# A change to a kernel

A Trainium2 kernel in Tile for eight cores. Each change is traced through the code before it is run; then its result is given, and at the end why.

## The inputs

From the reference program:

~~~python
kernel_name = 'mk_macaron_d1_jaxref_r8_ac37a9'
_drawn_inputs = setup_float32
def setup_float32(seed: int=0):
    np.random.seed(seed)
    _w = jnp.asarray
    def _L0_attn_setup():
        import jax, jax.numpy as jnp
        import numpy as np
        D_MODEL = 128
        NUM_HEADS = 16
        D_K = D_MODEL // NUM_HEADS
        BATCH, SEQ = (2, 256)
        key = jax.random.key(0)
        k = jax.random.split(key, 5)
        std = np.sqrt(2.0 / (D_MODEL + D_MODEL)).astype(np.float32)
        return {'x': jax.random.normal(k[0], (BATCH, SEQ, D_MODEL), dtype=jnp.float32), 'WQ': jax.random.normal(k[1], (D_MODEL, D_MODEL), dtype=jnp.float32) * std, 'WK': jax.random.normal(k[2], (D_MODEL, D_MODEL), dtype=jnp.float32) * std, 'WV': jax.random.normal(k[3], (D_MODEL, D_MODEL), dtype=jnp.float32) * std, 'WO': jax.random.normal(k[4], (D_MODEL, D_MODEL), dtype=jnp.float32) * std}
    _L0_attn_in = _L0_attn_setup()
    def _L0_ffn_setup():
        import jax, jax.numpy as jnp
        import numpy as np
        B, T, D, H, E, TOPK = (2, 256, 128, 256, 8, 2)
        key = jax.random.key(0)
        ks = jax.random.split(key, 5)
        s_in = 1.0 / np.sqrt(D)
        s_hid = 1.0 / np.sqrt(H)
        return {'x': jax.random.normal(ks[0], (B, T, D), dtype=jnp.float32), 'gate_w': jax.random.normal(ks[1], (E, D), dtype=jnp.float32) * s_in, 'w1': jax.random.normal(ks[2], (E, H, D), dtype=jnp.float32) * s_in, 'w2': jax.random.normal(ks[3], (E, D, H), dtype=jnp.float32) * s_hid, 'w3': jax.random.normal(ks[4], (E, H, D), dtype=jnp.float32) * s_in}
    _L0_ffn_in = _L0_ffn_setup()
    _d = {'L0_attn_x': _L0_attn_in['x'], 'L0_attn_WQ': _L0_attn_in['WQ'], 'L0_attn_WK': _L0_attn_in['WK'], 'L0_attn_WV': _L0_attn_in['WV'], 'L0_attn_WO': _L0_attn_in['WO'], 'L0_ffn_gate_w': _L0_ffn_in['gate_w'], 'L0_ffn_w1': _L0_ffn_in['w1'], 'L0_ffn_w2': _L0_ffn_in['w2'], 'L0_ffn_w3': _L0_ffn_in['w3']}
    _x0 = _d['L0_attn_x']
    _d['L0_attn_x'] = jax.random.normal(jax.random.fold_in(jax.random.key(0), 1), (16, 256, 128), dtype=_x0.dtype)
    del _x0
    return _d
def setup_float32(seed=0):
    import zlib
    import numpy as np
    out = dict(_drawn_inputs(seed))
    spreads = {}
    factors = {}
    for name, (base, spread) in spreads.items():
        noise = np.random.default_rng([zlib.crc32(name.encode()), seed]).standard_normal(out[name].shape)
        drawn = base * np.exp(spread * noise) if base else spread * noise
        out[name] = jnp.asarray(drawn.astype(out[name].dtype))
    for name, factor in factors.items():
        out[name] = (out[name] * factor).astype(out[name].dtype)
    return out
def setup_inputs():
    return {k: jnp.asarray(v).astype(jnp.bfloat16) for k, v in setup_float32(0).items()}
~~~

## The kernel

This version passes the check below.

~~~python
import contextlib
import numpy as np
import concourse.bass as bass
import concourse.tile as tile
from concourse import mybir
BF = mybir.dt.bfloat16
F32 = mybir.dt.float32
I32 = mybir.dt.int32
ALU = mybir.AluOpType
ACT = mybir.ActivationFunctionType
AX = mybir.AxisListType
EPS = 1e-5
E = 8
D = 128
BOUND = 60.0 * np.sqrt(8.0)
def input_shard_spec():
    return {"L0_attn_x": (("core_a", "core_b", "hbm"), None, None)}
def kernel(tc, ins, outs):
    nc = tc.nc
    x_in, out = ins["L0_attn_x"], outs[0]
    with contextlib.ExitStack() as st:
        P = st.enter_context(tc.sbuf_pool(name="P", bufs=1))
        W = st.enter_context(tc.sbuf_pool(name="W", bufs=2))
        PS = st.enter_context(tc.psum_pool(name="PS", bufs=1))
        def mm(out_, lhsT, rhs, start=True, stop=True, **k):
            nc.tensor.matmul(out_, lhsT, rhs, start=start, stop=stop, skip_group_check=True, **k)
        def m_tile(shape, dt=F32, name="m"):
            return PS.tile(shape, dt, name=name, tag="m", bufs=2)
        def h_tile(shape, name="hh"):
            return PS.tile(shape, F32, name=name, tag="h", bufs=4)
        nc.scalar.preload_act_table(ACT.Silu)
        x_bf = P.tile([128, 4, D], BF, name="x_bf")
        for s in range(2):
            nc.sync.dma_start(
                out=x_bf[:, 2 * s : 2 * s + 2, :], in_=x_in[s, :, :].rearrange("(t p) d -> p t d", p=128)
            )
        gn = P.tile([8, D], BF, name="gn")
        nc.scalar.dma_start(out=gn[:], in_=ins["L0_ffn_gate_w"][:, :])
        w1n = P.tile([128, E, 2, D], BF, name="w1n")
        w3n = P.tile([128, E, 2, D], BF, name="w3n")
        w2n = P.tile([128, E, 256], BF, name="w2n")
        chunks = ((0, 2), (2, 4), (4, 8))
        for i, (a, b) in enumerate(chunks):
            (nc.scalar if i == 0 else nc.sync).dma_start(
                out=w1n[:, a:b, :, :], in_=ins["L0_ffn_w1"][a:b, :, :].rearrange("e (p c) d -> p e c d", c=2)
            )
            nc.sync.dma_start(
                out=w3n[:, a:b, :, :], in_=ins["L0_ffn_w3"][a:b, :, :].rearrange("e (p c) d -> p e c d", c=2)
            )
            nc.sync.dma_start(out=w2n[:, a:b, :], in_=ins["L0_ffn_w2"][a:b, :, :].rearrange("e d h -> d e h"))
        wa = P.tile([128, 4, D], BF, name="wa")
        for i, n in enumerate(("WQ", "WK", "WV", "WO")):
            nc.sync.dma_start(out=wa[:, i, :], in_=ins["L0_attn_" + n][:, :])
        wz = P.tile([128, 512], BF, name="wz")
        nc.vector.memset(wz[:], 0.0)
        ones = P.tile([128, 128], BF, name="ones")
        nc.gpsimd.memset(ones[:], 1.0)
        ident = P.tile([128, 128], BF, name="ident")
        nc.gpsimd.affine_select(
            out=ident[:], in_=ones[:], compare_op=ALU.is_equal, fill=0.0, base=0, pattern=[[-1, 128]], channel_multiplier=1
        )
        mhalf = P.tile([128, 2], F32, name="mhalf")
        nc.gpsimd.memset(mhalf[:], -0.5)
        tie = P.tile([128, 2, E], F32, name="tie")
        for e in range(E):
            nc.gpsimd.memset(tie[:, :, e : e + 1], -1e-6 * e)
        cmask = P.tile([128, 128], BF, name="cmask")
        nc.gpsimd.affine_select(
            out=cmask[:], in_=ones[:], compare_op=ALU.is_ge, fill=0.0, base=0, pattern=[[1, 128]], channel_multiplier=-1
        )
        hm16 = P.tile([128, 16], F32, name="hm16")
        nc.gpsimd.memset(hm16[:], 1.0)
        nc.gpsimd.affine_select(
            out=hm16[:], in_=hm16[:], compare_op=ALU.is_ge, fill=0.0, base=0, pattern=[[-8, 16]], channel_multiplier=1
        )
        nc.gpsimd.affine_select(
            out=hm16[:], in_=hm16[:], compare_op=ALU.is_ge, fill=0.0, base=7, pattern=[[8, 16]], channel_multiplier=-1
        )
        hm4 = P.tile([128, 4], F32, name="hm4")
        nc.vector.reduce_max(out=hm4[:], in_=hm16[:].rearrange("p (g j) -> p j g", j=4), axis=AX.X)
        w1T = P.tile([128, 16, 128], BF, name="w1T")
        w3T = P.tile([128, 16, 128], BF, name="w3T")
        w2T = P.tile([128, 16, 128], BF, name="w2T")
        gT = P.tile([128, 8], BF, name="gT")
        done = set()
        def vcopy(out_, in_):
            nc.vector.tensor_copy(out=out_, in_=in_)
        def acopy(out_, in_):
            nc.scalar.copy(out_, in_)
        def weights(a, b, engines):
            for (src, dst), cp in zip(((w1n, w1T), (w3n, w3T), (w2n, w2T)), engines):
                pt = PS.tile([128, 2 * (b - a), 128], BF, name="pt", tag="y", bufs=2)
                for e in range(a, b):
                    for c in range(2):
                        blk = src[:, e, c::2] if src is w2n else src[:, e, c, :]
                        nc.tensor.transpose(pt[:, 2 * (e - a) + c, :], blk, ident[:])
                cp(dst[:, 2 * a : 2 * b, :], pt[:])
                yield
            for e in range(a, b):
                done.add(("w", e))
        def gate_weights():
            gtp = m_tile([128, 8], BF, name="gtp")
            nc.tensor.transpose(gtp[:], gn[:], ident[0:8, 0:8])
            vcopy(gT[:], gtp[:])
        def norm_T(xt, res, tag, cp):
            st6 = W.tile([128, 2, 6], F32, name="st6")
            mv = W.tile([128, 2, 2], F32, name="mv")
            rs = W.tile([128, 2], F32, name="rs")
            ve = W.tile([128, 2], F32, name="ve")
            xn = W.tile([128, 2, D], BF, name="xn" + tag)
            for t in range(2):
                nc.vector.bn_stats(out=st6[:, t, :], in_=xt(t))
            for t in range(2):
                nc.vector.bn_aggr(out=mv[:, t, :], in_=st6[:, t, :])
            nc.vector.tensor_scalar_add(out=ve[:], in0=mv[:, :, 1], scalar1=EPS)
            nc.gpsimd.tensor_tensor(out=rs[:], in0=ve[:], in1=mhalf[:], op=ALU.pow)
            yield
            for t in range(2):
                nc.vector.tensor_scalar(
                    out=xn[:, t, :], in0=xt(t), scalar1=mv[:, t, 0:1], scalar2=rs[:, t : t + 1],
                    op0=ALU.subtract, op1=ALU.mult,
                )
            yield
            pt = m_tile([128, 2, 128], BF, name="ptx")
            for t in range(2):
                nc.tensor.transpose(pt[:, t, :], xn[:, t, :], ident[:])
            xnT = W.tile([128, 256], BF, name="xnT" + tag)
            cp(xnT[:], pt[:].rearrange("p t q -> p (t q)"))
            res += [xn, xnT]
            yield
        xs_of, nT_of = {}, {}
        def prep(f, s, xt, cp):
            res = []
            yield from norm_T(xt, res, "f", vcopy)
            xn, xnT = res
            nT_of[f, s] = xnT
            done.add(("n", f, s))
            lp = m_tile([128, 2, E], name="lp")
            for t in range(2):
                mm(lp[:, t, :], xnT[:, t * 128 : (t + 1) * 128], gT[:])
            L = W.tile([128, 2, E], F32, name="L")
            nc.vector.tensor_tensor(out=L[:], in0=lp[:], in1=tie[:], op=ALU.add)
            M = W.tile([128, 2, 8], F32, name="M")
            for t in range(2):
                nc.vector.max(out=M[:, t, :], in_=L[:, t, :])
            dm = W.tile([128, 2], F32, name="dm")
            nc.vector.tensor_tensor(out=dm[:], in0=M[:, :, 0], in1=M[:, :, 1], op=ALU.subtract)
            yield
            th = W.tile([128, 2], F32, name="th")
            nc.scalar.activation(th[:], dm[:], ACT.Tanh, scale=0.5)
            a = W.tile([128, 2, E], F32, name="a")
            b = W.tile([128, 2, E], F32, name="b")
            q = W.tile([128, 2], F32, name="q")
            bc = lambda ap: ap.unsqueeze(2).to_broadcast([128, 2, E])
            nc.vector.tensor_tensor(out=a[:], in0=L[:], in1=bc(M[:, :, 0]), op=ALU.is_ge)
            nc.vector.tensor_tensor(out=b[:], in0=L[:], in1=bc(M[:, :, 1]), op=ALU.is_ge)
            yield
            nc.vector.tensor_scalar(out=q[:], in0=th[:], scalar1=-0.25, scalar2=0.25, op0=ALU.mult, op1=ALU.add)
            nc.vector.tensor_tensor(out=a[:], in0=a[:], in1=bc(th[:]), op=ALU.mult)
            nc.vector.scalar_tensor_tensor(out=a[:], in0=a[:], scalar=0.5, in1=bc(q[:]), op0=ALU.mult, op1=ALU.add)
            c = W.tile([128, 2, E], F32, name="c")
            nc.vector.tensor_tensor(out=c[:], in0=a[:], in1=b[:], op=ALU.mult)
            dg = W.tile([128, 2, E, 128], BF, name="dg")
            xs = W.tile([128, E, 2, 128], BF, name="xs")
            xs_of[f, s] = xs
            for e2 in range(4):
                es = slice(2 * e2, 2 * e2 + 2)
                nc.gpsimd.affine_select(
                    out=dg[:, :, es, :], in_=c[:, :, es].unsqueeze(3).to_broadcast([128, 2, 2, 128]),
                    compare_op=ALU.is_equal, fill=0.0, base=0,
                    pattern=[[0, 2], [0, 2], [-1, 128]], channel_multiplier=1,
                )
            yield
            for e2 in range(4):
                cb = m_tile([128, 2, 2, 128], name="cb")
                for t in range(2):
                    mm(cb[:, :, t, :], xn[:, t, :], dg[:, t, 2 * e2 : 2 * e2 + 2, :])
                cp(xs[:, 2 * e2 : 2 * e2 + 2, :, :], cb[:])
                done.add((f, s, e2))
                yield
        def step(sides, n=1):
            for _ in range(n):
                while sides:
                    try:
                        next(sides[0])
                        break
                    except StopIteration:
                        sides.pop(0)
        def need(sides, key):
            while key not in done:
                assert sides, key
                step(sides)
        def ffn(f, sides, rate, finish):
            y_of, late = {}, []
            def second(s, e, u):
                for c in range(2):
                    for t in range(2):
                        mm(
                            y_of[s][:, t, :], u[:, c, t * 128 : (t + 1) * 128], w2T[:, e * 2 + c, :],
                            start=(e == 0 and c == 0 and t == 0), stop=(e == E - 1 and c == 1 and t == 1),
                        )
                if e == E - 1:
                    finish(s, y_of[s])
            units = [(s, e) for s in range(2) for e in range(E)]
            sl_of = {}
            def gated(s, e):
                need(sides, (f, s, e // 2))
                h3 = h_tile([128, 2, 256], "h3")
                for c in range(2):
                    mm(h3[:, c, :], w3T[:, e * 2 + c, :], xs_of[f, s][:, e, :, :])
                u = W.tile([128, 2, 256], BF, name="u", bufs=4)
                nc.vector.tensor_tensor(out=u[:], in0=h3[:], in1=sl_of.pop((s, e))[:], op=ALU.mult)
                late.append((s, e, u))
            for i, (s, e) in enumerate(units):
                if e == 0:
                    y_of[s] = PS.tile([128, 2, D], F32, name="y", tag="y", bufs=2)
                need(sides, ("w", e))
                need(sides, ("n", f, s))
                h1 = h_tile([128, 2, 256], "h1")
                for c in range(2):
                    mm(h1[:, c, :], w1T[:, e * 2 + c, :], nT_of[f, s][:])
                sl = W.tile([128, 2, 256], BF, name="sl", bufs=3)
                nc.scalar.activation(sl[:], h1[:], ACT.Silu)
                sl_of[s, e] = sl
                if i:
                    gated(*units[i - 1])
                if len(late) > 1:
                    second(*late.pop(0))
                step(sides, rate)
            gated(*units[-1])
            while late:
                second(*late.pop(0))
        bnd = P.tile([128, 2, 2], F32, name="bnd")
        at_of, in_of = {}, {}
        def qkv(s, xt):
            res = []
            yield from norm_T(xt, res, "a", vcopy)
            xT = res[1]
            qk = m_tile([128, 2, 256], name="qk")
            mm(qk[:, 0, :], wa[:, 0, :], xT[:])
            mm(qk[:, 1, :], wa[:, 1, :], xT[:])
            qkT = W.tile([128, 2, 256], BF, name="qkT")
            vcopy(qkT[:], qk[:])
            yield
            qe = W.tile([128, 4, 256], BF, name="qe")
            for j in range(4):
                nc.vector.tensor_scalar_mul(out=qe[:, j, :], in0=qkT[:, 0, :], scalar1=hm4[:, j : j + 1])
            v = m_tile([128, 2, D], name="v")
            for t in range(2):
                mm(v[:, t, :], xT[:, t * 128 : (t + 1) * 128], wa[:, 2, :])
            yield
            va = W.tile([128, 2, 16, 9], BF, name="va")
            nc.gpsimd.memset(va[:, :, :, 8:9], 1.0)
            vcopy(va[:, :, :, 0:8], v[:].rearrange("p t (h d) -> p t h d", d=8))
            nc.vector.tensor_reduce(
                out=bnd[:, s, :], in_=qkT[:], axis=AX.X, op=ALU.max, apply_absolute_value=True
            )
            in_of[s] = qkT, qe, va
            done.add(("qkv", s))
            yield
        sc = float(1.0 / np.sqrt(8.0))
        def attend(s, sides, rate):
            qkT, qe, va = in_of[s]
            p0 = W.tile([128, 4, 2, 2, 256], BF, name="p0")
            p1 = W.tile([128, 4, 4, 128], BF, name="p1")
            def causal(ap):
                nc.gpsimd.affine_select(
                    out=ap, in_=ap, compare_op=ALU.is_ge, fill=0.0, base=0,
                    pattern=[[0, ap.shape[1]], [0, ap.shape[2]], [1, 128]], channel_multiplier=-1,
                )
            for g2 in range(0, 4, 2):
                for i in range(2):
                    for g in (g2, g2 + 1):
                        gs = slice(32 * g, 32 * g + 32)
                        s0 = h_tile([128, 2, 256], "s0")
                        mm(s0[:], qkT[gs, 1, 0:128], qe[gs, 2 * i : 2 * i + 2, :], tile_position=(32 * g, 0))
                        nc.scalar.activation(p0[:, g, i, :, :], s0[:], ACT.Exp, scale=sc)
                    causal(p0[:, g2 : g2 + 2, i, :, 0:128])
                    step(sides, rate)
                for g in (g2, g2 + 1):
                    gs = slice(32 * g, 32 * g + 32)
                    s1 = h_tile([128, 4, 128], "s1")
                    mm(s1[:], qkT[gs, 1, 128:256], qe[gs, :, 128:256], tile_position=(32 * g, 0))
                    nc.scalar.activation(p1[:, g, :, :], s1[:], ACT.Exp, scale=sc)
                causal(p1[:, g2 : g2 + 2, :, :])
                step(sides, rate)
            in_of[s] = p0, p1, va
        def after(s):
            p0, p1, va = in_of[s]
            o = PS.tile([128, 2, 16, 9], F32, name="o", tag="y", bufs=2)
            for h in range(16):
                g, j = h // 4, h % 4
                mm(o[:, 0, h, :], p0[:, g, j // 2, j % 2, 0:128], va[:, 0, h, :], start=(h == 0), stop=False)
                mm(o[:, 1, h, :], p0[:, g, j // 2, j % 2, 128:256], va[:, 0, h, :], start=False, stop=False)
                mm(o[:, 1, h, :], p1[:, g, j, :], va[:, 1, h, :], start=False, stop=(h == 15))
            rd = W.tile([128, 2, 16], F32, name="rd")
            nc.vector.reciprocal(out=rd[:], in_=o[:, :, :, 8])
            at = W.tile([128, 2, 16, 8], BF, name="at")
            nc.vector.tensor_tensor(
                out=at[:], in0=o[:, :, :, 0:8], in1=rd[:].unsqueeze(3).to_broadcast([128, 2, 16, 8]), op=ALU.mult
            )
            yield
            pt = m_tile([128, 2, 128], BF, name="pta")
            for t in range(2):
                nc.tensor.transpose(pt[:, t, :], at[:, t, :, :].rearrange("p h d -> p (h d)"), ident[:])
            aT = W.tile([128, 256], BF, name="aT")
            vcopy(aT[:], pt[:].rearrange("p t q -> p (t q)"))
            yield
            z = m_tile([128, 2, D], name="z")
            for t in range(2):
                mm(z[:, t, :], aT[:, t * 128 : (t + 1) * 128], wa[:, 3, :])
            resid(x2, z, x1, s)
            yield
        x1 = P.tile([128, 4, D], F32, name="x1")
        x2 = P.tile([128, 4, D], F32, name="x2")
        x3 = P.tile([128, 4, D], BF, name="x3")
        def resid(dst, ps, src, s):
            nc.vector.tensor_tensor(
                out=dst[:, 2 * s : 2 * s + 2, :], in0=ps[:], in1=src[:, 2 * s : 2 * s + 2, :], op=ALU.add
            )
        def rows(x, s):
            return lambda t: x[:, 2 * s + t, :]
        EN = mybir.EngineType
        every = P.tile([128, 2, 8, 256], BF, name="every")
        with tc.manual_schedule(engines={EN.PE}):
            warm = PS.tile([128, 512], F32, name="warm", tag="y", bufs=2)
            for _ in range(5):
                mm(warm[:], wz[:, 0:128], wz[:])
            gate_weights()
            first = [prep(1, 0, rows(x_bf, 0), acopy)]
            wts = [weights(0, 2, (vcopy, acopy, vcopy)), weights(2, 4, (acopy, vcopy, acopy))]
            step(first, 3)
            for _ in range(7):
                step(wts)
                step(first)
            need(first, (1, 0, 3))
            sides = wts + [weights(4, 8, (vcopy, acopy, vcopy)), prep(1, 1, rows(x_bf, 1), acopy)]
            def fin1(s, y):
                resid(x1, y, x_bf, s)
                sides.append(qkv(s, rows(x1, s)))
            ffn(1, sides, 2, fin1)
            need(sides, ("qkv", 0))
            attend(0, sides, 1)
            need(sides, ("qkv", 1))
            sides += [after(0), prep(2, 0, rows(x2, 0), vcopy)]
            attend(1, sides, 2)
            need(sides, (2, 0, 0))
            sides += [after(1), prep(2, 1, rows(x2, 1), acopy)]
            with tc.collective(
                replica_groups=[list(range(8))], shared_outs=[every[:, 0, :, :], every[:, 1, :, :]], sems=2
            ) as cc:
                def fin2(s, y):
                    resid(x3, y, x2, s)
                    cc.remote_dma_broadcast_einops(
                        every[:, s, :, :], x3[:, 2 * s : 2 * s + 2, :].rearrange("p t d -> p (t d)"),
                        remote_sem=cc.sems[s], repeat="R p f -> S p R f",
                    )
                ffn(2, sides, 2, fin2)
                for s in range(2):
                    cc.wait_inc(cc.sems[s], 16, acquire=[every[:, s, :, :]])
                    for t in range(2):
                        nc.sync.dma_start(
                            out=out.rearrange("(r s) (t p) d -> s t p r d", r=8, p=128)[s, t],
                            in_=every[:, s, :, t * 128 : (t + 1) * 128],
                        )
~~~

## The check

Each version is built for the chip and then run in the instruction-level simulator with its race detector on. The run must end, and the outputs must be finite and agree with the reference within bounds. A version can fail by a data race, a semaphore race, a deadlock, NaN or inf, wrong values, a read of memory that it has not written, or a refusal by the build. The simulator fills memory that was never written with NaN and refuses most reads of bytes that still belong to an earlier tile. Tile gives a tile its slot at its first write; tiles of one tag take their slots in the order in which the code first writes them, while other ready work may be reordered; a deadlock over slots is found when the kernel is built.

## Change 1, to the kernel above

~~~diff
--- before.py
+++ after.py
@@ -59,25 +59,27 @@
         nc.gpsimd.affine_select(
             out=ident[:], in_=ones[:], compare_op=ALU.is_equal, fill=0.0, base=0, pattern=[[-1, 128]], channel_multiplier=1
         )
-        mhalf = P.tile([128, 2], F32, name="mhalf")
-        nc.gpsimd.memset(mhalf[:], -0.5)
-        tie = P.tile([128, 2, E], F32, name="tie")
+        tie = P.tile([1, 2, E], BF, name="tie")
         for e in range(E):
-            nc.gpsimd.memset(tie[:, :, e : e + 1], -1e-6 * e)
+            nc.vector.memset(tie[:, :, e : e + 1], -1e-6 * e)
         cmask = P.tile([128, 128], BF, name="cmask")
-        nc.gpsimd.affine_select(
-            out=cmask[:], in_=ones[:], compare_op=ALU.is_ge, fill=0.0, base=0, pattern=[[1, 128]], channel_multiplier=-1
-        )
         hm16 = P.tile([128, 16], F32, name="hm16")
-        nc.gpsimd.memset(hm16[:], 1.0)
-        nc.gpsimd.affine_select(
-            out=hm16[:], in_=hm16[:], compare_op=ALU.is_ge, fill=0.0, base=0, pattern=[[-8, 16]], channel_multiplier=1
-        )
-        nc.gpsimd.affine_select(
-            out=hm16[:], in_=hm16[:], compare_op=ALU.is_ge, fill=0.0, base=7, pattern=[[8, 16]], channel_multiplier=-1
-        )
         hm4 = P.tile([128, 4], F32, name="hm4")
-        nc.vector.reduce_max(out=hm4[:], in_=hm16[:].rearrange("p (g j) -> p j g", j=4), axis=AX.X)
+        def late_consts():
+            nc.gpsimd.affine_select(
+                out=cmask[:], in_=ones[:], compare_op=ALU.is_ge, fill=0.0, base=0, pattern=[[1, 128]],
+                channel_multiplier=-1,
+            )
+            nc.gpsimd.memset(hm16[:], 1.0)
+            nc.gpsimd.affine_select(
+                out=hm16[:], in_=hm16[:], compare_op=ALU.is_ge, fill=0.0, base=0, pattern=[[-8, 16]],
+                channel_multiplier=1,
+            )
+            nc.gpsimd.affine_select(
+                out=hm16[:], in_=hm16[:], compare_op=ALU.is_ge, fill=0.0, base=7, pattern=[[8, 16]],
+                channel_multiplier=-1,
+            )
+            nc.vector.reduce_max(out=hm4[:], in_=hm16[:].rearrange("p (g j) -> p j g", j=4), axis=AX.X)
         w1T = P.tile([128, 16, 128], BF, name="w1T")
         w3T = P.tile([128, 16, 128], BF, name="w3T")
         w2T = P.tile([128, 16, 128], BF, name="w2T")
@@ -106,14 +108,14 @@
             st6 = W.tile([128, 2, 6], F32, name="st6")
             mv = W.tile([128, 2, 2], F32, name="mv")
             rs = W.tile([128, 2], F32, name="rs")
-            ve = W.tile([128, 2], F32, name="ve")
             xn = W.tile([128, 2, D], BF, name="xn" + tag)
             for t in range(2):
                 nc.vector.bn_stats(out=st6[:, t, :], in_=xt(t))
             for t in range(2):
                 nc.vector.bn_aggr(out=mv[:, t, :], in_=st6[:, t, :])
-            nc.vector.tensor_scalar_add(out=ve[:], in0=mv[:, :, 1], scalar1=EPS)
-            nc.gpsimd.tensor_tensor(out=rs[:], in0=ve[:], in1=mhalf[:], op=ALU.pow)
+            nc.gpsimd.tensor_scalar(
+                out=rs[:], in0=mv[:, :, 1], scalar1=EPS, scalar2=-0.5, op0=ALU.add, op1=ALU.pow
+            )
             yield
             for t in range(2):
                 nc.vector.tensor_scalar(
@@ -137,29 +139,29 @@
             done.add(("n", f, s))
             lp = m_tile([128, 2, E], name="lp")
             for t in range(2):
-                mm(lp[:, t, :], xnT[:, t * 128 : (t + 1) * 128], gT[:])
-            L = W.tile([128, 2, E], F32, name="L")
-            nc.vector.tensor_tensor(out=L[:], in0=lp[:], in1=tie[:], op=ALU.add)
+                mm(lp[:, t, :], xnT[:, t * 128 : (t + 1) * 128], gT[:], start=(t == 0), stop=False)
+            mm(lp[:], ones[0:1, :], tie[0:1, :, :], start=False)
             M = W.tile([128, 2, 8], F32, name="M")
             for t in range(2):
-                nc.vector.max(out=M[:, t, :], in_=L[:, t, :])
-            dm = W.tile([128, 2], F32, name="dm")
-            nc.vector.tensor_tensor(out=dm[:], in0=M[:, :, 0], in1=M[:, :, 1], op=ALU.subtract)
-            yield
-            th = W.tile([128, 2], F32, name="th")
-            nc.scalar.activation(th[:], dm[:], ACT.Tanh, scale=0.5)
-            a = W.tile([128, 2, E], F32, name="a")
-            b = W.tile([128, 2, E], F32, name="b")
-            q = W.tile([128, 2], F32, name="q")
+                nc.vector.max(out=M[:, t, :], in_=lp[:, t, :])
+            yield
             bc = lambda ap: ap.unsqueeze(2).to_broadcast([128, 2, E])
-            nc.vector.tensor_tensor(out=a[:], in0=L[:], in1=bc(M[:, :, 0]), op=ALU.is_ge)
-            nc.vector.tensor_tensor(out=b[:], in0=L[:], in1=bc(M[:, :, 1]), op=ALU.is_ge)
-            yield
-            nc.vector.tensor_scalar(out=q[:], in0=th[:], scalar1=-0.25, scalar2=0.25, op0=ALU.mult, op1=ALU.add)
-            nc.vector.tensor_tensor(out=a[:], in0=a[:], in1=bc(th[:]), op=ALU.mult)
-            nc.vector.scalar_tensor_tensor(out=a[:], in0=a[:], scalar=0.5, in1=bc(q[:]), op0=ALU.mult, op1=ALU.add)
+            sm = W.tile([128, 2], F32, name="sm")
+            z = W.tile([128, 2, E], F32, name="zg")
+            th = W.tile([128, 2, E], F32, name="th")
+            keep = W.tile([128, 2, E], F32, name="keep")
             c = W.tile([128, 2, E], F32, name="c")
-            nc.vector.tensor_tensor(out=c[:], in0=a[:], in1=b[:], op=ALU.mult)
+            nc.vector.tensor_tensor(out=sm[:], in0=M[:, :, 0], in1=M[:, :, 1], op=ALU.add)
+            nc.vector.scalar_tensor_tensor(
+                out=z[:], in0=lp[:], scalar=2.0, in1=bc(sm[:]), op0=ALU.mult, op1=ALU.subtract
+            )
+            nc.vector.tensor_tensor(out=keep[:], in0=lp[:], in1=bc(M[:, :, 1]), op=ALU.is_ge)
+            nc.gpsimd.tensor_scalar_mul(out=keep[:], in0=keep[:], scalar1=0.25)
+            nc.scalar.activation(th[:], z[:], ACT.Tanh, scale=0.5)
+            yield
+            nc.vector.scalar_tensor_tensor(
+                out=c[:], in0=th[:], scalar=1.0, in1=keep[:], op0=ALU.add, op1=ALU.mult
+            )
             dg = W.tile([128, 2, E, 128], BF, name="dg")
             xs = W.tile([128, E, 2, 128], BF, name="xs")
             xs_of[f, s] = xs
@@ -240,7 +242,7 @@
             mm(qk[:, 0, :], wa[:, 0, :], xT[:])
             mm(qk[:, 1, :], wa[:, 1, :], xT[:])
             qkT = W.tile([128, 2, 256], BF, name="qkT")
-            vcopy(qkT[:], qk[:])
+            acopy(qkT[:], qk[:])
             yield
             qe = W.tile([128, 4, 256], BF, name="qe")
             for j in range(4):
@@ -252,9 +254,6 @@
             va = W.tile([128, 2, 16, 9], BF, name="va")
             nc.gpsimd.memset(va[:, :, :, 8:9], 1.0)
             vcopy(va[:, :, :, 0:8], v[:].rearrange("p t (h d) -> p t h d", d=8))
-            nc.vector.tensor_reduce(
-                out=bnd[:, s, :], in_=qkT[:], axis=AX.X, op=ALU.max, apply_absolute_value=True
-            )
             in_of[s] = qkT, qe, va
             done.add(("qkv", s))
             yield
@@ -282,7 +281,10 @@
                     s1 = h_tile([128, 4, 128], "s1")
                     mm(s1[:], qkT[gs, 1, 128:256], qe[gs, :, 128:256], tile_position=(32 * g, 0))
                     nc.scalar.activation(p1[:, g, :, :], s1[:], ACT.Exp, scale=sc)
-                causal(p1[:, g2 : g2 + 2, :, :])
+                nc.vector.tensor_tensor(
+                    out=p1[:, g2 : g2 + 2, :, :], in0=p1[:, g2 : g2 + 2, :, :], op=ALU.mult,
+                    in1=cmask[:].unsqueeze(1).unsqueeze(1).to_broadcast([128, 2, 4, 128]),
+                )
                 step(sides, rate)
             in_of[s] = p0, p1, va
         def after(s):
@@ -322,44 +324,51 @@
             return lambda t: x[:, 2 * s + t, :]
         EN = mybir.EngineType
         every = P.tile([128, 2, 8, 256], BF, name="every")
+        warm = PS.tile([128, 512], F32, name="warm", tag="y", bufs=2)
+        for _ in range(5):
+            mm(warm[:], wz[:, 0:128], wz[:])
+        gate_weights()
+        pa, pb = [prep(1, 0, rows(x_bf, 0), acopy)], [prep(1, 1, rows(x_bf, 1), acopy)]
+        wts = [weights(0, 2, (vcopy, acopy, vcopy)), weights(2, 4, (acopy, vcopy, acopy)),
+               weights(4, 8, (vcopy, acopy, vcopy))]
+        step(pa, 3)
+        step(wts, 1)
+        step(pa, 3)
+        step(wts, 2)
+        step(pb, 6)
+        sides = pa + wts + pb
+        def fin1(s, y):
+            resid(x1, y, x_bf, s)
+            if s == 0:
+                late_consts()
+                q = [qkv(0, rows(x1, 0))]
+                need(q, ("qkv", 0))
+        ffn(1, sides, 2, fin1)
         with tc.manual_schedule(engines={EN.PE}):
-            warm = PS.tile([128, 512], F32, name="warm", tag="y", bufs=2)
-            for _ in range(5):
-                mm(warm[:], wz[:, 0:128], wz[:])
-            gate_weights()
-            first = [prep(1, 0, rows(x_bf, 0), acopy)]
-            wts = [weights(0, 2, (vcopy, acopy, vcopy)), weights(2, 4, (acopy, vcopy, acopy))]
-            step(first, 3)
-            for _ in range(7):
-                step(wts)
-                step(first)
-            need(first, (1, 0, 3))
-            sides = wts + [weights(4, 8, (vcopy, acopy, vcopy)), prep(1, 1, rows(x_bf, 1), acopy)]
-            def fin1(s, y):
-                resid(x1, y, x_bf, s)
-                sides.append(qkv(s, rows(x1, s)))
-            ffn(1, sides, 2, fin1)
-            need(sides, ("qkv", 0))
+            sides = [qkv(1, rows(x1, 1))]
             attend(0, sides, 1)
             need(sides, ("qkv", 1))
             sides += [after(0), prep(2, 0, rows(x2, 0), vcopy)]
             attend(1, sides, 2)
             need(sides, (2, 0, 0))
-            sides += [after(1), prep(2, 1, rows(x2, 1), acopy)]
-            with tc.collective(
-                replica_groups=[list(range(8))], shared_outs=[every[:, 0, :, :], every[:, 1, :, :]], sems=2
-            ) as cc:
-                def fin2(s, y):
-                    resid(x3, y, x2, s)
-                    cc.remote_dma_broadcast_einops(
-                        every[:, s, :, :], x3[:, 2 * s : 2 * s + 2, :].rearrange("p t d -> p (t d)"),
-                        remote_sem=cc.sems[s], repeat="R p f -> S p R f",
+            sides += [after(1)]
+            step(sides, 10)
+        sides += [prep(2, 1, rows(x2, 1), acopy)]
+        step(sides, 6)
+        with tc.collective(
+            replica_groups=[list(range(8))], shared_outs=[every[:, 0, :, :], every[:, 1, :, :]], sems=2
+        ) as cc:
+            def fin2(s, y):
+                resid(x3, y, x2, s)
+                cc.remote_dma_broadcast_einops(
+                    every[:, s, :, :], x3[:, 2 * s : 2 * s + 2, :].rearrange("p t d -> p (t d)"),
+                    remote_sem=cc.sems[s], repeat="R p f -> S p R f",
+                )
+            ffn(2, sides, 2, fin2)
+            for s in range(2):
+                cc.wait_inc(cc.sems[s], 16, acquire=[every[:, s, :, :]])
+                for t in range(2):
+                    nc.sync.dma_start(
+                        out=out.rearrange("(r s) (t p) d -> s t p r d", r=8, p=128)[s, t],
+                        in_=every[:, s, :, t * 128 : (t + 1) * 128],
                     )
-                ffn(2, sides, 2, fin2)
-                for s in range(2):
-                    cc.wait_inc(cc.sems[s], 16, acquire=[every[:, s, :, :]])
-                    for t in range(2):
-                        nc.sync.dma_start(
-                            out=out.rearrange("(r s) (t p) d -> s t p r d", r=8, p=128)[s, t],
-                            in_=every[:, s, :, t * 128 : (t + 1) * 128],
-                        )
~~~

### Trace

1. Hunks in diff order.
- Constants: `mhalf` goes. `tie` becomes `[1, 2, E]` BF, filled by the vector engine. `cmask`, `hm16` and `hm4` are written by `late_consts()`.
- `norm_T`: `ve` goes, and `rs` comes from one GpSimd `tensor_scalar` (add, pow).
- `prep`: `lp` accumulates three matmuls. `L`, `dm`, `a`, `b`, `q` go; `sm`, `zg`, `keep` and a wider `th` come.
- `qkv`: `qkT` is copied by `acopy`, and the `bnd` reduction goes.
- `attend`: `p1` is multiplied by `cmask` instead of selected.
- Main body: warm-up, weights, `ffn(1)`, `prep(2, 1)` and `ffn(2)` with the collective leave `manual_schedule`. `qkv(0)` is emitted inside `fin1`.

2. Removed names. `mhalf` and `ve` have no remaining reader. `bnd` has none either, since only the deleted reduction named it. A tile never written and never read takes no slot.

3. Who writes the late constants before their readers? The first `hm4` read is `scalar1=hm4[:, j : j + 1]` in `qkv(0)`. `fin1` for `s == 0` calls `late_consts()` first, then `need(q, ("qkv", 0))`. `qkv(1)` and `attend` come after `ffn(1)`. `ones` is a `P` tile written at the top. Inside the function the order for `hm16` and `hm4` is memset, two selects, then reduce, all on tracked tiles. Closed by `late_consts()` standing before `q = [qkv(0, ...)]`.

4. `norm_T` on GpSimd. `mv[:, :, 1]` is a `[128, 2]` fp32 SBUF view written by both `bn_aggr` calls. No PSUM operand reaches GpSimd. The result is (var + EPS)^-0.5, as before. `keep` is also SBUF, and its in-place scale by 0.25 reads and writes the same elements.

5. `lp` accumulation. `lp` is `[128, 2, 8]` fp32, 64 bytes in one bank. At t=0 start is True: the bank's bits are cleared and columns 0-7 written. At t=1 start is False: bits of columns 8-15 are clear, so it overwrites. The third matmul, `mm(lp[:], ones[0:1, :], tie[0:1, :, :], start=False)`, has K=1, M=128, N=16; all bits are set, so it adds. The Trainium skill's PSUM page states exactly this: one `first_mm` clears the whole bank, and a later matmul without it adds or overwrites by bit. The operands are both BF and start at partition 0.
Could t=1 run before t=0 now that `prep(1, ...)` is outside `manual_schedule`? Both wait for the same `xnT` and `gT`, so neither becomes ready earlier; two TensorE accesses to one bank of a tensor keep queue order under Tile. The third overlaps both outputs. This order is the riskiest dependence, but nothing printed reverses it.

6. Does the K=1 matmul form a different row tile from the two K=128 ones on the same bank? Row tile 0 lies within the rows that the full matmuls occupy, and no `tile_position` is given. The TensorE page of the Trainium skill has matmuls start and end in program order, with concurrency for differing row groups; these overlap. No concurrent disjoint row tiles exist here.

7. `tie` values: -1e-6·e in bf16 has an error below one percent and stays strictly ordered for e=0..7. Eight vector memsets cover all 16 elements of partition 0; only partition 0 is read.

8. Gate arithmetic. With m0, m1 the two largest: z = 2·lp - (m0+m1). The top expert gets m0-m1 and the second gets m1-m0. c = (tanh(z/2)+1)·0.25·[lp ≥ m1]. Top: 0.25+0.25·th; second: 0.25-0.25·th. The old code gave q+0.5·th = 0.25+0.25·th and q = 0.25-0.25·th. They agree. Each vector instruction has one PSUM input (`lp`) and one SBUF broadcast. `lp` now lives across a yield, but no other `m` tile is emitted between that yield and the `z` and `keep` reads, because `step` stays on `sides[0]`.

9. `cmask` product. `cmask[p, q]` is 1 where q-p ≥ 0, the condition of `causal`. The broadcast is `[128, 2, 4, 128]`, equal to the `p1` slice, and in place on identical elements. Could inf·0 give NaN? Scores come from normalised rows with weight spread about 0.088, so q·k/√8 has a spread near 1; Exp stays far from the bf16 limit. All eight `p1` blocks of the slice are written by the two Exp activations first.

10. Generator counts. `prep` yields 3 + 1 + 1 + 1 + 4 = 10 times. `step(pa, 3)` twice leaves four `cb` steps; `step(pb, 6)` leaves four. `step(wts, 3 in all)` emits w1T, w3T and w2T of experts 0-1, but `("w", 0)` is added only on resumption. In `ffn(1)`, i=0, `need` runs four `cb` steps of `pa`; the fifth step pops `pa`, resumes `weights(0, 2)` to its end, and emits the first `pt` of `weights(2, 4)`. Then rate 2 emits the other two. i=1 emits two of `weights(4, 8)`. i=2 finds `("w", 2)` done, emits `second(0, 0)`, then the last `pt`; `pb` resumes and ends by i=4 or 5. At i=4 `("w", 4)` is done, since it was added when `pb` was reached.

11. Tag `y`, 2 slots, in first-write order: `warm`, six `pt`, two `pt`, `y_of[0]` (i=2), last `pt`, then `y_of[1]`. `y_of[0]` ends at i=9, where `second(0, 7)` calls `fin1(0)`; `y_of[1]` is first written at i=10. At most two are live, so program order always has a free slot. A `[128, 8, 128]` BF `pt` is 2048 bytes, one bank. Banks: m 2 + h 4 + y 2 = 8.

12. Tag `m` at `fin1(0)`: `sides` is empty by i=9, so `ptx`, `qk`, `v` meet no half-open `lp`. Tags `xnf`, `dg`, `xs` have two buffers: `pa` and `pb` hold both, and `prep(2, 0)` writes only after `ffn(1)` is fully emitted. No slot cycle.

13. Attention part. `attend(0, sides, 1)` makes 6 steps, and `qkv(1)` has 6 yields, so `("qkv", 1)` is done. `attend(1, sides, 2)` makes 12 steps: 3 of `after(0)`, 9 of `prep(2, 0)`, passing `(2, 0, 0)`. `step(sides, 10)` finishes `prep(2, 0)` and all of `after(1)`, including `resid(x2, z, x1, s)`; an empty list ends `step` harmlessly. `prep(2, 1)` then reads complete `x2` rows, and its four `cb` steps run in `ffn(2)` long before unit 8.

14. `y_of` under free PE order: only e=0, c=0, t=0 carries start. t=0 and t=1 read the same `u` and `w2T`, so the reasoning of step 5 applies. In the manual block `o` keeps its order.

15. Collective: broadcasts, `cc.sems[s]`, the wait of 16 and the `acquire` lists are unchanged apart from indentation. `x3` halves are written by `resid` before each send. How a block boundary of `manual_schedule` is scheduled is not printed; no semaphore there is hand-written.

16. Weighing. No new operand breaks an engine rule, no read precedes its writer, and slots close in program order. The riskiest access is the three-matmul `lp` group outside manual order, closed by `start=(t == 0)` with common inputs and same-bank queue order. A residual doubt is the PE reordering outside the block. The forecast is a pass.

Verdict before the run: it passes the check (chance of passing: 81 in 100).

### Result

The version was refused by the build.

~~~text
AssertionError: tensor_scalar on nc.gpsimd: op0=add and op1=pow must each be one of bypass, add, subtract, mult, max, min, is_equal, is_gt, is_ge, is_le, is_lt, the Pool engine's TENSOR_SCALAR op set (neuron-cc: NCC_IXCG966 "Instruction engine check failed (Pool)"; a bit-vector op pair is a Vector-engine-only form there, NCC_IBIR766). not_equal and the bit-vector ops run on nc.vector.tensor_scalar; divide, pow, mod and abs_max on neither engine's tensor_scalar
~~~

## Why change 1 failed

Another version passed the same check. Against the failing version:

~~~diff
--- before.py
+++ after.py
@@ -59,6 +59,8 @@
         nc.gpsimd.affine_select(
             out=ident[:], in_=ones[:], compare_op=ALU.is_equal, fill=0.0, base=0, pattern=[[-1, 128]], channel_multiplier=1
         )
+        mhalf = P.tile([128, 2], F32, name="mhalf")
+        nc.vector.memset(mhalf[:], -0.5)
         tie = P.tile([1, 2, E], BF, name="tie")
         for e in range(E):
             nc.vector.memset(tie[:, :, e : e + 1], -1e-6 * e)
@@ -113,9 +115,9 @@
                 nc.vector.bn_stats(out=st6[:, t, :], in_=xt(t))
             for t in range(2):
                 nc.vector.bn_aggr(out=mv[:, t, :], in_=st6[:, t, :])
-            nc.gpsimd.tensor_scalar(
-                out=rs[:], in0=mv[:, :, 1], scalar1=EPS, scalar2=-0.5, op0=ALU.add, op1=ALU.pow
-            )
+            ve = W.tile([128, 2], F32, name="ve")
+            nc.vector.tensor_scalar_add(out=ve[:], in0=mv[:, :, 1], scalar1=EPS)
+            nc.gpsimd.tensor_tensor(out=rs[:], in0=ve[:], in1=mhalf[:], op=ALU.pow)
             yield
             for t in range(2):
                 nc.vector.tensor_scalar(
~~~

`norm_T` was changed to compute the reciprocal square root in one GpSimd instruction:

`nc.gpsimd.tensor_scalar(out=rs[:], in0=mv[:, :, 1], scalar1=EPS, scalar2=-0.5, op0=ALU.add, op1=ALU.pow)`

The message gives the deciding rule: on `nc.gpsimd`, both ops of a `tensor_scalar` must come from a fixed list (bypass, add, subtract, mult, max, min and five comparisons). `add` is in it, `pow` is not. The message adds that `pow` runs on neither engine's `tensor_scalar`. The builder therefore asserts at an instruction of this form. `norm_T` is its only source, and `prep` for `pa` is the first generator stepped that reaches it. Shapes, values and schedule play no part.

The passing kernel took the power in another instruction form: `nc.vector.tensor_scalar_add(...)` into `ve`, then `nc.gpsimd.tensor_tensor(out=rs[:], in0=ve[:], in1=mhalf[:], op=ALU.pow)`. The repair restores that pair in its second hunk and the exponent tile `mhalf` in its first, now filled by `nc.vector.memset`. This is a cure: the refused op pair is gone and the arithmetic is the same. The other new Pool form, `nc.gpsimd.tensor_scalar_mul` on `keep`, stays in the passing version.

On a chip. The build refuses this version, so no program exists and nothing reaches a chip.

The trace in hindsight. Step 4 went wrong. It visited the very instruction and closed it with "No PSUM operand reaches GpSimd. The result is (var + EPS)^-0.5, as before." Memory space and arithmetic were checked; whether Pool's `tensor_scalar` accepts `op1=ALU.pow` was assumed. Step 16's "No new operand breaks an engine rule" rests on that gap.

The diff showed the warning: the working code kept `pow` in a `tensor_tensor` with a whole tile `mhalf` of -0.5 as its exponent, although other constants there are immediates, such as `scalar1=-0.25`. A constant tile kept only for that suggests the scalar form was unavailable. The exact rule comes from the message.

Step 8's "Each vector instruction has one PSUM input" holds only for the reads of `lp`; the instructions that write `sm` and `c` have none, which is harmless. Step 12 is true but short: it gives `pa` and `pb` both `xnf` buffers and lets `prep(2, 0)` follow, but does not count the last writer, `prep(2, 1)`. The passing version keeps those lines, so no slot fault follows. Its passing run agrees with the accumulation and slot findings of steps 5 and 11.

To carry over. When a change folds a Pool `tensor_tensor` with a constant tile into a `tensor_scalar` with immediates, check each of `op0` and `op1` against that instruction form's op set on that engine; `pow` is accepted in Pool's `tensor_tensor` here but refused in `tensor_scalar`.
